# A change to a kernel

A Trainium2 kernel in Tile. Each change is traced through the code before it is run; then its result is given, and at the end why.

## The inputs

From the reference program:

~~~python
kernel_name = 'mk_conv_preact_d2_conv_nhwc32_825e79'
~~~

The reference program's inputs, by name, type and shape:

~~~text
x: float32 [16, 256, 32, 32]
L0_conv_pos_embedding: float32 [1, 1024, 256]
L0_conv_w_qkv: float32 [256, 384]
L0_conv_w_out: float32 [128, 256]
L0_conv_b_out: float32 [256]
L0_conv_w_ff1: float32 [256, 128]
L0_conv_b_ff1: float32 [128]
L0_conv_w_ff2: float32 [128, 256]
L0_conv_b_ff2: float32 [256]
L0_conv_g1: float32 [256]
L0_conv_beta1: float32 [256]
L0_conv_g2: float32 [256]
L0_conv_beta2: float32 [256]
L1_conv_rel_h: float32 [1, 256, 1, 32]
L1_conv_rel_w: float32 [1, 256, 32, 1]
L1_conv_gate_w: float32 [256, 256, 3]
L1_conv_gate_b: float32 [256]
L1_conv_in_proj_w: float32 [1024, 256]
L1_conv_conv_w: float32 [512, 1, 4]
L1_conv_conv_b: float32 [512]
L1_conv_x_proj_w: float32 [144, 512]
L1_conv_dt_proj_w: float32 [512, 16]
L1_conv_dt_proj_b: float32 [512]
L1_conv_A_log: float32 [512, 64]
L1_conv_D: float32 [512]
L1_conv_out_proj_w: float32 [256, 512]
~~~

## The kernel

This version passes the check below. Lines that stand in the diff are not repeated here, as marked.

~~~python
from contextlib import ExitStack
from itertools import chain
import concourse.bass as bass
import concourse.tile as tile
from concourse import mybir
from concourse._compat import with_exitstack
# ... lines 7 to 12 stand in the diff
PSUM = bass.MemoryType.PSUM
DRAM = bass.MemoryType.DRAM
P = 128
C = 256
KC = C // P
L = 1024
HL = 512
NG = 16
HEADS, DH = 4, 32
INNER = HEADS * DH
NJ = L // P
DI = 512
ND = DI // P
# ... lines 26 to 31 stand in the diff
    ("b_out", KC), ("b_ff2", KC), ("g1", KC), ("beta1", KC), ("g2", KC), ("beta2", KC),
    ("b_ff1", 1), ("conv_b", ND), ("dt_b", ND), ("D", ND),
    ("conv_w", ND * CONV), ("rel_h", KC * 32), ("rel_w", KC * 32), ("A_log", ND * NS),
):
    _COLS[_name] = (_n, _w)
    _n += _w
NV = _n
@with_exitstack
def attention_then_scan_kernel(
    ctx: ExitStack,
    tc: tile.TileContext,
    x: bass.AP,
    pos: bass.AP,
    w_qk: bass.AP,
    w_v: bass.AP,
    w_out: bass.AP,
    w_ff1: bass.AP,
    w_ff2: bass.AP,
    w_gate: bass.AP,
    w_in: bass.AP,
    w_x: bass.AP,
    w_dt: bass.AP,
    w_o: bass.AP,
    gate_bias: bass.AP,
    vecs: bass.AP,
    out: bass.AP,
):
    nc = tc.nc
    B = x.shape[0]
# ... lines 61 to 121 stand in the diff
        return wide.tile([P, L + 2 + CONV], F32, name=name, tag="wide")[:, :n]
    def hwork(name):
# ... lines 124 to 211 stand in the diff
                    nc.tensor.matmul(
# ... lines 213 to 223 stand in the diff
                    nc.tensor.matmul(
# ... lines 225 to 258 stand in the diff
                        i = hf * (NJ // 2) + c
# ... lines 260 to 342 stand in the diff
                for k in range(KC):
                    nc.tensor.matmul(
# ... lines 345 to 367 stand in the diff
                for d in range(ND):
                    nc.tensor.matmul(
# ... lines 370 to 496 stand in the diff
    import numpy as np
    import concourse.bacc as bacc
    from concourse.bass_utils import run_bass_kernel_spmd
    a0 = {k[8:]: np.asarray(v) for k, v in inputs.items() if k.startswith("L0_conv_")}
    a1 = {k[8:]: np.asarray(v) for k, v in inputs.items() if k.startswith("L1_conv_")}
    x = np.asarray(inputs["x"])
    B = x.shape[0]
    def by_part(v, k):
        return v.reshape(k, P, -1).transpose(1, 0, 2).reshape(P, -1)
    qkv = a0["w_qkv"].reshape(C, 3, HEADS, DH)
    parts = {
        "b_out": by_part(a0["b_out"], KC), "b_ff2": by_part(a0["b_ff2"], KC),
        "g1": by_part(a0["g1"], KC), "beta1": by_part(a0["beta1"], KC),
        "g2": by_part(a0["g2"], KC), "beta2": by_part(a0["beta2"], KC),
        "b_ff1": by_part(a0["b_ff1"], 1),
        "conv_b": by_part(a1["conv_b"], ND), "dt_b": by_part(a1["dt_proj_b"], ND),
        "D": by_part(a1["D"], ND), "conv_w": by_part(a1["conv_w"], ND),
        "rel_h": by_part(a1["rel_h"], KC), "rel_w": by_part(a1["rel_w"], KC),
        "A_log": by_part(a1["A_log"], ND),
    }
    arrays = {
        "x": x.reshape(B, C, L),
        "pos": a0["pos_embedding"][0].T,
        "w_qk": qkv[:, :2].transpose(0, 2, 1, 3).reshape(C, 2 * INNER),
        "w_v": qkv[:, 2].reshape(C, INNER),
        "w_out": a0["w_out"],
        "w_ff1": a0["w_ff1"],
        "w_ff2": a0["w_ff2"],
        "w_gate": a1["gate_w"].transpose(1, 2, 0),
        "w_in": a1["in_proj_w"].T,
        "w_x": a1["x_proj_w"].T,
        "w_dt": a1["dt_proj_w"].T,
        "w_o": a1["out_proj_w"].T,
        "gate_bias": a1["gate_b"][None],
        "vecs": np.concatenate([parts[n] for n in _COLS], axis=1),
    }
    arrays = {f"in_{k}_dram": np.ascontiguousarray(v) for k, v in arrays.items()}
    nc = bacc.Bacc("TRN2", target_bir_lowering=False, num_devices=1)
    args = [
        nc.dram_tensor(k, v.shape, mybir.dt.from_np(v.dtype), kind="ExternalInput").ap()
        for k, v in arrays.items()
    ]
    args.append(nc.dram_tensor("out_0_dram", (B, C, L), F32, kind="ExternalOutput").ap())
    with tile.TileContext(nc) as tc:
        attention_then_scan_kernel(tc, *args)
    r = run_bass_kernel_spmd(nc, [arrays], core_ids=[0])
    return r.results[0]["out_0_dram"].reshape(x.shape)
~~~

## The check

Each version is built for the chip and then run in the instruction-level simulator with its race detector on. The run must end, and the outputs must be finite and agree with the reference within bounds. A version can fail by a data race, a semaphore race, a deadlock, NaN or inf, wrong values, a read of memory that it has not written, or a refusal by the build. The simulator fills memory that was never written with NaN and refuses most reads of bytes that still belong to an earlier tile. Tile gives a tile its slot at its first write; tiles of one tag take their slots in the order in which the code first writes them, while other ready work may be reordered; a deadlock over slots is found when the kernel is built.

## Change 1, to the kernel above

~~~diff
--- before.py
+++ after.py
@@ -7,6 +7,7 @@
 from concourse.bass import ds, ts
 from concourse.masks import make_identity
 F32 = mybir.dt.float32
+BF16 = mybir.dt.bfloat16
 AF = mybir.ActivationFunctionType
 ALU = mybir.AluOpType
 AX = mybir.AxisListType
@@ -26,6 +27,10 @@
 NS = 64
 RANK = 16
 CONV = 4
+TB = 256
+NT = L // TB
+SLOTS = 32
+UNITS = ND * NT * 2 * 8
 _COLS = {}
 _n = 0
 for _name, _w in (
@@ -61,61 +66,21 @@
     def pool(name, bufs, **kw):
         return ctx.enter_context(tc.tile_pool(name=name, bufs=bufs, **kw))
     const = pool("const", 1)
-    xres = pool("xres", 2)
-    xpads = pool("xpads", 2)
-    wide = pool("wide", 10)
-    upool = pool("upool", 2 * ND)
-    dtp = pool("dtp", 1)
-    dels = pool("dels", 2)
+    wts = pool("wts", 1)
+    wide = pool("wide", 8)
     half = pool("half", 4)
-    ptp = pool("ptp", 3)
+    pcp = pool("pcp", 2)
+    ptp = pool("ptp", 4)
     small = pool("small", 2)
-    scan = pool("scan", 2)
-    bcd = pool("bcd", 2, space=DRAM)
-    mm = pool("mm", 3, space=PSUM)
+    dutp = pool("dutp", 5)
+    blk = pool("blk", 2)
+    hst = pool("hst", 1)
+    dram = pool("dram", 2, space=DRAM)
+    dram1 = pool("dram1", 1, space=DRAM)
+    aps = pool("aps", 4, space=PSUM)
+    yps = pool("yps", 1, space=PSUM)
     accp = pool("accp", 1, space=PSUM)
-    yps = pool("yps", 1, space=PSUM)
-    vec = const.tile([P, NV], F32, name="vec")
-    nc.sync.dma_start(vec, vecs)
-    def col(name, i=0, n=1):
-        o, w = _COLS[name]
-        assert i + n <= w
-        return vec[:, o + i : o + i + n]
-    def weight(name, src, k):
-        t = const.tile([P, k, src.shape[-1]], F32, name=name)
-        nc.sync.dma_start(t, src.rearrange("(k p) e -> p k e", p=P))
-        return t
-    wqk_s = weight("wqk_s", w_qk, KC)
-    wv_s = weight("wv_s", w_v, KC)
-    wout_s = weight("wout_s", w_out, 1)
-    wff1_s = weight("wff1_s", w_ff1, KC)
-    wff2_s = weight("wff2_s", w_ff2, 1)
-    win_s = weight("win_s", w_in, KC)
-    wx_s = weight("wx_s", w_x, ND)
-    wo_s = weight("wo_s", w_o, ND)
-    wg_s = const.tile([P, KC, 3, C], F32, name="wg_s")
-    nc.sync.dma_start(wg_s, w_gate.rearrange("(k p) t o -> p k t o", p=P))
-    wdt_s = const.tile([RANK, DI], F32, name="wdt_s")
-    nc.sync.dma_start(wdt_s, w_dt)
-    gate_b = const.tile([P, HL], F32, name="gate_b")
-    for q in range(2):
-        nc.sync.dma_start(gate_b[:, ts(q, C)], gate_bias.partition_broadcast(P))
-    ident = const.tile([P, P], F32, name="ident")
-    make_identity(nc, ident)
-    fold = const.tile([P, 2, P], F32, name="fold")
-    nc.vector.memset(fold, 0.0)
-    for i in range(2):
-        for j in range(2):
-            nc.vector.tensor_copy(
-                fold[ts(j, 64), i, ts(i, 64)], ident[ts(j, 64), ts(j, 64)]
-            )
-    avg = const.tile([P, P], F32, name="avg")
-    nc.vector.memset(avg, 1.0 / C)
-    eps = const.tile([P, 1], F32, name="eps")
-    nc.vector.memset(eps, 1e-5)
-    a_neg = const.tile([P, ND * NS], F32, name="a_neg")
-    nc.scalar.activation(a_neg, col("A_log", 0, ND * NS), AF.Exp)
-    nc.vector.tensor_scalar(a_neg, a_neg, -1.0, None, ALU.mult)
+    mm = pool("mm", 2, space=PSUM)
     def psum(name, dims=P):
         return mm.tile([P, HL], F32, name=name, tag="mm")[:dims]
     def work(name, n=L):
@@ -124,88 +89,178 @@
         return half.tile([P, HL], F32, name=name, tag="half")
     def hs(h):
         return ts(h, HL)
+    vec = const.tile([P, NV], F32, name="vec")
+    nc.sync.dma_start(vec, vecs)
+    def col(name, i=0, n=1):
+        o, w = _COLS[name]
+        assert i + n <= w
+        return vec[:, o + i : o + i + n]
+    gate_b = const.tile([P, HL], F32, name="gate_b")
+    for q in range(2):
+        nc.sync.dma_start(gate_b[:, ts(q, C)], gate_bias.partition_broadcast(P))
+    ident = const.tile([P, P], F32, name="ident")
+    make_identity(nc, ident)
+    avg = const.tile([P, P], F32, name="avg")
+    nc.vector.memset(avg, 1.0 / C)
+    eps = const.tile([P, 1], F32, name="eps")
+    nc.vector.memset(eps, 1e-5)
+    cwh = const.tile([P, ND * CONV], F32, name="cwh")
+    nc.vector.tensor_scalar(cwh, col("conv_w", 0, ND * CONV), 0.5, None, ALU.mult)
+    cbh = const.tile([P, ND], F32, name="cbh")
+    nc.vector.tensor_scalar(cbh, col("conv_b", 0, ND), 0.5, None, ALU.mult)
+    a_neg = work("a_neg", ND * NS)
+    nc.scalar.activation(a_neg, col("A_log", 0, ND * NS), AF.Exp)
+    nc.vector.tensor_scalar(a_neg, a_neg, -1.0, None, ALU.mult)
+    acol = const.tile([P, DI // 2], F32, name="acol")
+    for k in range(ND):
+        ps = psum("acol_ps")
+        for j in range(2):
+            nc.tensor.matmul(
+                ps[ts(j, NS), :64], a_neg[:, ts(k, NS)], ident[:, j:P:2], start=True, stop=True
+            )
+        nc.scalar.copy(acol[:, ts(k, 64)], ps[:, :64])
+    pick = const.tile([96, 16, 2, NS], BF16, name="pick")
+    for p in range(3):
+        r = ts(p, 32)
+        v = ident[r, r].rearrange("p (i j) -> p i j", j=2)
+        nc.vector.tensor_copy(pick[r], v.unsqueeze(3).to_broadcast([32, 16, 2, NS]))
+    par = const.tile([P, 2], F32, name="par")
+    turn = const.tile([P, 32], F32, name="turn")
+    grid = ident.rearrange("p (g r) -> p g r", g=4)
+    for j in range(2):
+        nc.vector.tensor_reduce(par[:, j : j + 1], grid[:, :, j:16:2], AX.XY, ALU.add)
+    nc.vector.tensor_tensor(
+        turn.rearrange("p (g c) -> p g c", g=4), grid[:, :, 0:16:2], grid[:, :, 1:16:2], ALU.add
+    )
+    rel = dram1.tile([C, L], F32, name="rel", tag="rel")
+    for k in range(KC):
+        t = work("rel_s").rearrange("p (i j) -> p i j", j=32)
+        rh = col("rel_h", 32 * k, 32).unsqueeze(1).to_broadcast([P, 32, 32])
+        rw = col("rel_w", 32 * k, 32).unsqueeze(2).to_broadcast([P, 32, 32])
+        nc.vector.tensor_copy(t, rh)
+        nc.vector.tensor_tensor(t, t, rw, ALU.add)
+        nc.sync.dma_start(rel[ts(k, P), :], t)
+    def weights(*specs):
+        w = wts.tile([P, 4672], F32, name="w", tag="w")
+        at, views = 0, []
+        for src, k in specs:
+            n = src.shape[-1]
+            if k == 0:
+                v = w[: src.shape[0], at : at + n]
+                nc.sync.dma_start(v, src)
+                at += n
+            else:
+                v = w[:, at : at + k * n].rearrange("p (k e) -> p k e", k=k)
+                nc.sync.dma_start(v, src.rearrange("(k p) e -> p k e", p=P))
+                at += k * n
+            views.append(v)
+        return views
     def grouped(ap):
         return ap.rearrange("p (h g t) -> p h g t", g=NG, t=2)
     def over_group(s):
         return s.unsqueeze(1).unsqueeze(3).to_broadcast([P, L // (2 * NG), NG, 2])
     def group_norm(src, dst):
-        def mean_of(parts, name):
-            s = small.tile([P, KC, NG], F32, name=f"{name}_s", tag=f"{name}_s")
-            for k in range(KC):
-                view = parts[k].rearrange("p (h g t) -> p g h t", g=NG, t=2)
-                nc.vector.tensor_reduce(s[:, k, :], view, AX.XY, ALU.add)
+        def sum_of(part, s, k):
+            view = part.rearrange("p (h g t) -> p g h t", g=NG, t=2)
+            nc.vector.tensor_reduce(s[:, k, :], view, AX.XY, ALU.add)
+        def mean_of(s, name):
             m = psum(f"{name}_ps")[:, :NG]
             for k in range(KC):
                 nc.tensor.matmul(m, avg, s[:, k, :], start=(k == 0), stop=(k == KC - 1))
             return m
         per = C / (C * L / NG)
-        m = mean_of(src, "gn_m")
-        mean = small.tile([P, NG], F32, name="gn_mean", tag="gn_mean")
-        nc.vector.tensor_scalar(mean, m, per, None, ALU.mult)
-        yield
-        sq = []
+        s = small.tile([P, KC, NG], F32, name="gn_s", tag="gn_s")
         for k in range(KC):
-            nc.vector.tensor_tensor(
-                grouped(dst[k]), grouped(src[k]), over_group(mean), ALU.subtract
-            )
+            sum_of(src[k], s, k)
+            yield
+        m = mean_of(s, "gn_m")
+        yield
+        nc.vector.tensor_scalar(m, m, per, None, ALU.mult)
+        s = small.tile([P, KC, NG], F32, name="gn_q", tag="gn_s")
+        for k in range(KC):
+            nc.vector.tensor_tensor(grouped(dst[k]), grouped(src[k]), over_group(m), ALU.subtract)
+            yield
             q = work("gn_sq")
             nc.scalar.activation(q, dst[k], AF.Square)
-            sq.append(q)
-            yield
-        v = mean_of(sq, "gn_v")
-        rstd = small.tile([P, NG], F32, name="gn_rstd", tag="gn_rstd")
-        nc.scalar.activation(rstd, v, AF.Ln, bias=eps, scale=per)
-        nc.scalar.activation(rstd, rstd, AF.Exp, scale=-0.5)
+            yield
+            sum_of(q, s, k)
+            yield
+        v = mean_of(s, "gn_v")
+        yield
+        nc.scalar.activation(v, v, AF.Ln, bias=eps, scale=per)
+        nc.scalar.activation(v, v, AF.Exp, scale=-0.5)
         yield
         for k in range(KC):
-            nc.vector.tensor_tensor(
-                grouped(dst[k]), grouped(dst[k]), over_group(rstd), ALU.mult
-            )
+            nc.vector.tensor_tensor(grouped(dst[k]), grouped(dst[k]), over_group(v), ALU.mult)
             yield
     def layer_norm(src, dst, g, b):
+        vs = []
         for h in range(2):
             m = psum("ln_m")
             for k in range(KC):
                 nc.tensor.matmul(m, avg, src[k][:, hs(h)], start=(k == 0), stop=(k == KC - 1))
-            v = psum("ln_v")
+            yield
+            qs = []
             for k in range(KC):
                 d = dst[k][:, hs(h)]
                 nc.vector.tensor_tensor(d, src[k][:, hs(h)], m, ALU.subtract)
+            yield
+            for k in range(KC):
                 q = hwork("ln_sq")
-                nc.scalar.activation(q, d, AF.Square)
-                nc.tensor.matmul(v, avg, q, start=(k == 0), stop=(k == KC - 1))
-            r = hwork("ln_r")
-            nc.scalar.activation(r, v, AF.Ln, bias=eps)
-            nc.scalar.activation(r, r, AF.Exp, scale=-0.5)
-            yield
+                nc.scalar.activation(q, dst[k][:, hs(h)], AF.Square)
+                qs.append(q)
+            yield
+            v = psum("ln_v")
+            for k in range(KC):
+                nc.tensor.matmul(v, avg, qs[k], start=(k == 0), stop=(k == KC - 1))
+            vs.append(v)
+            yield
+        for v in vs:
+            nc.scalar.activation(v, v, AF.Ln, bias=eps)
+        for v in vs:
+            nc.scalar.activation(v, v, AF.Exp, scale=-0.5)
+        yield
+        for h in range(2):
             for k in range(KC):
                 d = dst[k][:, hs(h)]
-                nc.vector.scalar_tensor_tensor(d, d, col(g, k), r, ALU.mult, ALU.mult)
-                nc.vector.tensor_scalar(d, d, col(b, k), None, ALU.add)
+                nc.vector.tensor_tensor(d, d, vs[h], ALU.mult)
+            yield
+        for h in range(2):
+            for k in range(KC):
+                d = dst[k][:, hs(h)]
+                nc.scalar.activation(d, d, AF.Identity, bias=col(b, k), scale=col(g, k))
             yield
     state = [dict() for _ in range(B)]
+    def load_x(b, src):
+        xs = []
+        for k in range(KC):
+            t = work("xs")
+            nc.sync.dma_start(t, src[ts(k, P), :])
+            xs.append(t)
+        return xs
+    def store(dst, tiles):
+        for k, t in enumerate(tiles):
+            nc.sync.dma_start(dst[ts(k, P), :], t)
     def attention_layer(b):
-        X = xres.tile([P, KC, L], F32, name="X", tag="X")
-        state[b]["X"] = X
-        nc.gpsimd.dma_start(X, x[b].rearrange("(k p) l -> p k l", p=P))
-        tok = []
-        for k in range(KC):
-            t = work("tok")
-            nc.gpsimd.dma_start(t, pos[ts(k, P), :])
-            tok.append(t)
-        yield
-        xs = [X[:, k, :] for k in range(KC)]
+        wqk_s, wv_s, wout_s, wff1_s, wff2_s = weights(
+            (w_qk, KC), (w_v, KC), (w_out, 1), (w_ff1, KC), (w_ff2, 1)
+        )
+        xs = load_x(b, x[b])
+        tok = load_x(b, pos)
+        yield
         gn = [work("gn") for _ in range(KC)]
         yield from group_norm(xs, gn)
         for k in range(KC):
             nc.vector.tensor_tensor(tok[k], tok[k], gn[k], ALU.add)
-        yield
+            yield
+        kept = dram.tile([C, L], F32, name="kept", tag="kept")
+        store(kept, tok)
         xn = [work("xn") for _ in range(KC)]
         yield from layer_norm(tok, xn, "g1", "beta1")
         vv = []
         for g in range(2):
             t = work("vv").rearrange("p (j h e) -> p j h e", j=NJ // 2, h=HEADS)
-            nc.gpsimd.memset(t[:, :, :, DH:], 1.0)
+            nc.vector.memset(t[:, :, :, DH:], 1.0)
             ps = psum("v_ps").rearrange("p (j e) -> p j e", j=NJ // 2)
             for j in range(NJ // 2):
                 for k in range(KC):
@@ -213,11 +268,13 @@
                         ps[:, j, :], xn[k][:, ts(g * (NJ // 2) + j, P)], wv_s[:, k, :],
                         start=(k == 0), stop=(k == KC - 1),
                     )
+            yield
             nc.scalar.copy(t[:, :, :, :DH], ps.rearrange("p j (h d) -> p j h d", h=HEADS))
             vv.append(t)
-            yield
         def query_key(pair):
             qa, ka = work("qa"), work("ka")
+            for e in range(2):
+                nc.vector.memset(ka[2 * DH * e + DH : 2 * DH * e + DH + 1], 1.0)
             for hf in range(2):
                 ps = psum("qk_ps")
                 for k in range(KC):
@@ -225,34 +282,40 @@
                         ps, wqk_s[:, k, ts(pair, P)], xn[k][:, hs(hf)],
                         start=(k == 0), stop=(k == KC - 1),
                     )
+                yield
                 for e in range(2):
                     o = 2 * DH * e
                     nc.scalar.activation(
                         qa[o : o + DH, hs(hf)], ps[o : o + DH], AF.Copy, scale=DH**-0.5
                     )
                     nc.scalar.copy(ka[o : o + DH, hs(hf)], ps[o + DH : o + 2 * DH])
-            for e in range(2):
-                nc.gpsimd.memset(ka[2 * DH * e + DH : 2 * DH * e + DH + 1], 1.0)
+            yield
             return qa, ka
         ao = sums = None
         for pair in range(HEADS // 2):
-            qa, ka = query_key(pair)
-            yield
+            qa, ka = yield from query_key(pair)
             mx = small.tile([P, 2, NJ, 2], F32, name="mx", tag="mx")
+            waiting = []
+            def maxima():
+                for s, e, c, hf in waiting:
+                    nc.vector.tensor_reduce(mx[:, e, c, hf : hf + 1], s, AX.X, ALU.max)
+                waiting.clear()
             for c in range(NJ):
                 for hf in range(2):
+                    maxima()
                     for e in range(2):
                         r = ds(2 * DH * e, DH)
                         s = psum("s_ps")
-                        nc.tensor.matmul(
-                            s, qa[r, ts(c, P)], ka[r, hs(hf)], start=True, stop=True
-                        )
-                        nc.vector.tensor_reduce(mx[:, e, c, hf : hf + 1], s, AX.X, ALU.max)
+                        nc.tensor.matmul(s, qa[r, ts(c, P)], ka[r, hs(hf)], start=True, stop=True)
+                        waiting.append((s, e, c, hf))
                     yield
+            maxima()
             neg = small.tile([P, 2, NJ], F32, name="neg", tag="neg")
             nc.vector.tensor_reduce(neg, mx, AX.X, ALU.max, negate=True)
+            yield
             for e in range(2):
                 o = 2 * DH * e + DH
+                rows = []
                 for hf in range(2):
                     row = psum("row_ps", 1)
                     for c in range(NJ // 2):
@@ -260,83 +323,154 @@
                         nc.tensor.matmul(
                             row[:, ts(c, P)], neg[:, e, i : i + 1], ident, start=True, stop=True
                         )
-                    nc.scalar.copy(qa[o : o + 1, hs(hf)], row)
-            yield
+                    rows.append(row)
+                yield
+                for hf in range(2):
+                    nc.scalar.copy(qa[o : o + 1, hs(hf)], rows[hf])
+                yield
             if pair == 0:
                 ao, sums = work("ao"), work("sums")
             for hf in range(2):
                 av = accp.tile([P, HL], F32, name="av", tag="av")
-                for j in range(NJ):
-                    pts = []
-                    for e in range(2):
-                        r = ds(2 * DH * e, DH + 1)
-                        s = psum("st_ps")
-                        nc.tensor.matmul(
-                            s, ka[r, ts(j, P)], qa[r, hs(hf)], start=True, stop=True
-                        )
-                        pt = ptp.tile([P, HL], F32, name="pt", tag="pt")
-                        nc.scalar.activation(pt, s, AF.Exp)
-                        pts.append(pt)
+                pts = []
+                def values(j):
                     for e in range(2):
                         nc.tensor.matmul(
                             av[ts(e, 2 * DH)],
                             vv[j // (NJ // 2)][:, j % (NJ // 2), 2 * pair + e, :], pts[e],
                             start=(j == 0), stop=(j == NJ - 1),
                         )
+                    pts.clear()
+                for j in range(NJ):
+                    if pts:
+                        values(j - 1)
+                    for e in range(2):
+                        r = ds(2 * DH * e, DH + 1)
+                        s = psum("st_ps")
+                        nc.tensor.matmul(s, ka[r, ts(j, P)], qa[r, hs(hf)], start=True, stop=True)
+                        pt = ptp.tile([P, HL], F32, name="pt", tag="pt")
+                        nc.scalar.activation(pt, s, AF.Exp)
+                        pts.append(pt)
                     yield
+                values(NJ - 1)
+                yield
                 for e in range(2):
                     h, o = 2 * pair + e, 2 * DH * e
                     nc.scalar.copy(ao[ts(h, DH), hs(hf)], av[o : o + DH])
                     nc.scalar.copy(sums[ts(h, DH), hs(hf)], av[o + DH : o + 2 * DH])
-            yield
+                yield
+        tok = load_x(b, kept)
         for hf in range(2):
             nc.vector.reciprocal(sums[:, hs(hf)], sums[:, hs(hf)])
+            yield
             nc.vector.tensor_tensor(ao[:, hs(hf)], ao[:, hs(hf)], sums[:, hs(hf)], ALU.mult)
+            yield
+        for hf in range(2):
+            outs = []
             for k in range(KC):
                 ps = psum("o_ps")
                 nc.tensor.matmul(ps, wout_s[:, 0, ts(k, P)], ao[:, hs(hf)], start=True, stop=True)
+                outs.append(ps)
+            yield
+            for k in range(KC):
                 t = tok[k][:, hs(hf)]
-                nc.vector.scalar_tensor_tensor(t, ps, col("b_out", k), t, ALU.add, ALU.add)
-            yield
+                nc.vector.scalar_tensor_tensor(t, outs[k], col("b_out", k), t, ALU.add, ALU.add)
+            yield
+        xs = load_x(b, x[b])
         xn = [work("xn2") for _ in range(KC)]
         yield from layer_norm(tok, xn, "g2", "beta2")
         for k in range(KC):
-            nc.gpsimd.tensor_tensor(xs[k], xs[k], tok[k], ALU.add)
+            nc.vector.tensor_tensor(xs[k], xs[k], tok[k], ALU.add)
+            yield
         hdn = work("hdn")
+        f1 = []
         for hf in range(2):
             ps = psum("f1_ps")
             for k in range(KC):
                 nc.tensor.matmul(
                     ps, wff1_s[:, k, :], xn[k][:, hs(hf)], start=(k == 0), stop=(k == KC - 1)
                 )
-            nc.scalar.activation(hdn[:, hs(hf)], ps, AF.Gelu, bias=col("b_ff1"))
+            f1.append(ps)
+            yield
         for hf in range(2):
+            nc.scalar.activation(hdn[:, hs(hf)], f1[hf], AF.Gelu, bias=col("b_ff1"))
+        yield
+        for hf in range(2):
+            outs = []
             for k in range(KC):
                 ps = psum("f2_ps")
                 nc.tensor.matmul(ps, wff2_s[:, 0, ts(k, P)], hdn[:, hs(hf)], start=True, stop=True)
+                outs.append(ps)
+            yield
+            for k in range(KC):
                 t = xs[k][:, hs(hf)]
-                nc.vector.scalar_tensor_tensor(t, ps, col("b_ff2", k), t, ALU.add, ALU.add)
-            yield
+                nc.vector.scalar_tensor_tensor(t, outs[k], col("b_ff2", k), t, ALU.add, ALU.add)
+            yield
+        state[b]["xs"] = xs
+        xr = dram.tile([C, L], F32, name="xr", tag="xr")
+        state[b]["xr"] = xr
+        store(xr, xs)
     def scan_inputs(b):
-        X = state[b]["X"]
-        xp = xpads.tile([P, KC, L + 2], F32, name="xp", tag="xp")
-        state[b]["xp"] = xp
-        nc.gpsimd.memset(xp[:, :, 0:1], 0.0)
-        nc.gpsimd.memset(xp[:, :, L + 1 : L + 2], 0.0)
-        body = [xp[:, k, 1 : L + 1] for k in range(KC)]
-        yield from group_norm([X[:, k, :] for k in range(KC)], body)
+        st = state[b]
+        wx_s, win_s, wdt_s, wg_s = weights(
+            (w_x, ND), (w_in, KC), (w_dt, 0), (w_gate.rearrange("c t o -> c (t o)"), KC)
+        )
+        wg_s = wg_s.rearrange("p k (t o) -> p k t o", t=3)
+        xs = st.pop("xs")
+        xp = [work("xp", L + 2) for _ in range(KC)]
+        body = [t[:, 1 : L + 1] for t in xp]
+        for t in xp:
+            nc.vector.memset(t[:, 0:1], 0.0)
+            nc.vector.memset(t[:, L + 1 : L + 2], 0.0)
+        yield from group_norm(xs, body)
+        del xs
+        rels = load_x(b, rel)
+        yield
+        yield
         for k in range(KC):
-            v = body[k].rearrange("p (i j) -> p i j", j=32)
-            rh = col("rel_h", 32 * k, 32).unsqueeze(1).to_broadcast([P, 32, 32])
-            rw = col("rel_w", 32 * k, 32).unsqueeze(2).to_broadcast([P, 32, 32])
-            nc.vector.tensor_tensor(v, v, rh, ALU.add)
-            nc.vector.tensor_tensor(v, v, rw, ALU.add)
-            yield
+            nc.vector.tensor_tensor(body[k], body[k], rels[k], ALU.add)
+            yield
+        del rels
+        zs = dram.tile([DI, L], F32, name="zs", tag="zs")
+        for d in range(ND):
+            z = work("z")
+            for hf in range(2):
+                ps = psum("z_ps")
+                for k in range(KC):
+                    nc.tensor.matmul(
+                        ps, win_s[:, k, ds(DI + d * P, P)], body[k][:, hs(hf)],
+                        start=(k == 0), stop=(k == KC - 1),
+                    )
+                yield
+                t = hwork("z_t")
+                nc.scalar.activation(t, ps, AF.Tanh, scale=0.5)
+                yield
+                nc.vector.scalar_tensor_tensor(z[:, hs(hf)], t, 1.0, ps, ALU.add, ALU.mult)
+            nc.sync.dma_start(zs[ts(d, P), :], z)
+        gs = dram.tile([C, L], F32, name="gs", tag="gs")
+        for o in range(KC):
+            g = work("g")
+            for hf in range(2):
+                ps = psum("g_ps")
+                for q in range(2):
+                    first = o * HL + hf * 2 + q
+                    for i in range(3 * KC):
+                        k, t = divmod(i, 3)
+                        nc.tensor.matmul(
+                            ps[:, ts(q, C)], xp[k][:, ds(first + t, P, 4)], wg_s[:, k, t, :],
+                            start=(i == 0), stop=(i == 3 * KC - 1),
+                        )
+                    yield
+                nc.vector.tensor_tensor(ps, ps, gate_b, ALU.add)
+                yield
+                nc.scalar.activation(g[:, hs(hf)], ps, AF.Tanh, scale=0.5)
+            nc.sync.dma_start(gs[ts(o, P), :], g)
         us = []
+        ud = dram.tile([DI, L], F32, name="ud", tag="ud")
         for d in range(ND):
             up = work("up", L + CONV - 1)
-            nc.gpsimd.memset(up[:, : CONV - 1], 0.0)
-            u = upool.tile([P, L], F32, name="u", tag="u")
+            nc.vector.memset(up[:, : CONV - 1], 0.0)
+            u = work("u")
             last = d * CONV + CONV - 1
             for hf in range(2):
                 ps = psum("u_ps")
@@ -345,23 +479,27 @@
                         ps, win_s[:, k, ts(d, P)], body[k][:, hs(hf)],
                         start=(k == 0), stop=(k == KC - 1),
                     )
+                yield
                 nc.scalar.copy(up[:, ds(CONV - 1 + hf * HL, HL)], ps)
                 nc.scalar.activation(
                     u[:, hs(hf)], ps, AF.Identity,
-                    bias=col("conv_b", d), scale=col("conv_w", last),
+                    bias=cbh[:, d : d + 1], scale=cwh[:, last : last + 1],
                 )
-            yield
+                yield
             for t in range(CONV - 1):
+                i = d * CONV + t
                 nc.vector.scalar_tensor_tensor(
-                    u, up[:, t : t + L], col("conv_w", d * CONV + t), u, ALU.mult, ALU.add
+                    u, up[:, t : t + L], cwh[:, i : i + 1], u, ALU.mult, ALU.add
                 )
+                yield
+            nc.scalar.activation(up[:, :L], u, AF.Tanh)
+            yield
+            nc.vector.scalar_tensor_tensor(u, up[:, :L], 1.0, u, ALU.add, ALU.mult)
             us.append(u)
             yield
-        for u in us:
-            nc.scalar.activation(u, u, AF.Silu)
-        yield
-        dt = dtp.tile([RANK, L], F32, name="dt", tag="dt")
-        bc = work("bc")
+            nc.sync.dma_start(ud[ts(d, P), :], u)
+        del xp, body
+        dt, bc = work("dt"), work("bc")
         for hf in range(2):
             for dst, lo, n in ((dt, 0, RANK), (bc, RANK, 2 * NS)):
                 ps = psum("x_ps", n)
@@ -370,127 +508,268 @@
                         ps, wx_s[:, d, lo : lo + n], us[d][:, hs(hf)],
                         start=(d == 0), stop=(d == ND - 1),
                     )
-                nc.scalar.copy(dst[:, hs(hf)], ps)
-            yield
-        rows = bcd.tile([2 * NS, L], F32, name="rows", tag="rows")
-        nc.gpsimd.dma_start(rows, bc)
-        state[b].update(us=us, dt=dt, rows=rows)
-        yield
-    def deltas(b, d):
-        delta = dels.tile([P, L], F32, name="delta", tag="delta", bufs=1)
-        for hf in range(2):
-            ps = psum("d_ps")
-            nc.tensor.matmul(
-                ps, wdt_s[:, ts(d, P)], state[b]["dt"][:, hs(hf)], start=True, stop=True
-            )
-            o = delta[:, hs(hf)]
-            e, s, l = hwork("sp_e"), hwork("sp_s"), hwork("sp_l")
-            nc.scalar.activation(e, ps, AF.Abs, bias=col("dt_b", d))
-            nc.scalar.activation(e, e, AF.Exp, scale=-1.0)
-            nc.vector.tensor_scalar(s, e, 1.0, None, ALU.add)
-            nc.scalar.activation(l, s, AF.Ln)
-            nc.vector.scalar_tensor_tensor(e, s, 1.0, e, ALU.subtract, ALU.subtract)
-            nc.vector.tensor_tensor(l, l, e, ALU.subtract)
-            nc.scalar.activation(o, ps, AF.Relu, bias=col("dt_b", d))
-            nc.vector.tensor_tensor(o, o, l, ALU.add)
-        du = dels.tile([P, L], F32, name="du", tag="du", bufs=1)
-        nc.vector.tensor_tensor(du, delta, state[b]["us"][d], ALU.mult)
-        return delta, du
-    def scan_layer(b, side):
-        us, rows = state[b]["us"], state[b]["rows"]
+                yield
+                nc.scalar.copy(dst[:n, hs(hf)], ps)
+        rows = dram.tile([2 * NS, L], F32, name="rows", tag="rows")
+        yield
+        nc.sync.dma_start(rows, bc)
+        dps = dram.tile([ND * 3 * P, L], BF16, name="dps", tag="dps")
+        dus = dram.tile([ND * NT * P, TB], F32, name="dus", tag="dus")
+        dpv = dps.rearrange("(k p q) t -> k q p t", p=3, q=P)
+        duv = dus.rearrange("(k t h m r) c -> k h r m t c", k=ND, t=NT, h=2, r=4)
         for d in range(ND):
-            delta, du = deltas(b, d)
-            y4 = [yps.tile([P, 2, HL], F32, name="y", tag=f"y{i}") for i in range(2)]
-            hhs = []
-            for n in range(NS):
-                bt = scan.tile([P, L], F32, name="bt", tag="bt")
-                ct = scan.tile([P, L], F32, name="ct", tag="ct")
-                nc.sync.dma_start(bt, rows[n : n + 1].partition_broadcast(P))
-                nc.sync.dma_start(ct, rows[NS + n : NS + n + 1].partition_broadcast(P))
-                da = scan.tile([P, L], F32, name="da", tag="da")
-                at = d * NS + n
-                nc.scalar.activation(da, delta, AF.Exp, scale=a_neg[:, at : at + 1])
-                hh = scan.tile([P, L], F32, name="hh", tag="hh", bufs=4)
-                nc.vector.tensor_tensor(hh, du, bt, ALU.mult)
-                nc.vector.tensor_tensor_scan(hh, da, hh, 0.0, ALU.mult, ALU.add)
-                nc.vector.tensor_tensor(hh, hh, ct, ALU.mult)
-                hhs.append(hh)
-                if n % 2 == 0:
-                    continue
-                for hf in range(2):
-                    for j in range(2):
-                        for i in range(2):
-                            nc.tensor.matmul(
-                                y4[i][ts(j, 64), hf, :], ident[ts(i, 64), ts(i, 64)],
-                                hhs[j][ts(i, 64), hs(hf)],
-                                start=(n == 1), stop=(n == NS - 1),
-                            )
-                hhs = []
-                next(side, None)
+            delta = work("delta")
+            pss = []
             for hf in range(2):
-                y = psum("y_ps")
-                for i in range(2):
-                    t = hwork("yq")
-                    nc.scalar.copy(t, y4[i][:, hf, :])
-                    nc.tensor.matmul(y, fold[:, i, :], t, start=(i == 0), stop=(i == 1))
-                u = us[d][:, hs(hf)]
-                nc.vector.scalar_tensor_tensor(u, u, col("D", d), y, ALU.mult, ALU.add)
+                ps = psum("d_ps")
+                nc.tensor.matmul(ps, wdt_s[:, ts(d, P)], dt[:RANK, hs(hf)], start=True, stop=True)
+                pss.append(ps)
+            yield
+            es = [hwork("sp_e") for _ in range(2)]
+            for e, ps in zip(es, pss):
+                nc.scalar.activation(e, ps, AF.Abs, bias=col("dt_b", d))
+                nc.scalar.activation(e, e, AF.Exp, scale=-1.0)
+                nc.scalar.activation(ps, ps, AF.Relu, bias=col("dt_b", d))
+            yield
+            ss = [hwork("sp_s") for _ in range(2)]
+            for s, e in zip(ss, es):
+                nc.vector.tensor_scalar(s, e, 1.0, None, ALU.add)
+                nc.vector.scalar_tensor_tensor(e, s, 1.0, e, ALU.subtract, ALU.subtract)
+            yield
+            for s in ss:
+                nc.scalar.activation(s, s, AF.Ln)
+            yield
             for hf in range(2):
-                ps = psum("z_ps")
-                for k in range(KC):
-                    nc.tensor.matmul(
-                        ps, win_s[:, k, ds(DI + d * P, P)],
-                        state[b]["xp"][:, k, ds(1 + hf * HL, HL)],
-                        start=(k == 0), stop=(k == KC - 1),
+                nc.vector.tensor_tensor(ss[hf], ss[hf], es[hf], ALU.subtract)
+                nc.vector.tensor_tensor(delta[:, hs(hf)], ss[hf], pss[hf], ALU.add)
+                yield
+            del es, ss, pss
+            du = work("du")
+            nc.vector.tensor_tensor(du, delta, us[d], ALU.mult)
+            yield
+            for hh in range(2):
+                for r in range(4):
+                    at = 64 * hh + 16 * r
+                    nc.sync.dma_start(
+                        duv[d, hh, r], du[at : at + 16].rearrange("m (t c) -> m t c", t=NT)
                     )
-                z = hwork("z")
-                nc.scalar.activation(z, ps, AF.Silu)
-                u = us[d][:, hs(hf)]
-                nc.vector.tensor_tensor(u, u, z, ALU.mult)
+            for hf in range(2):
+                pc = pcp.tile([P, 3, HL], BF16, name="pc", tag="pc")
+                o = delta[:, hs(hf)]
+                nc.scalar.copy(pc[:, 0, :], o)
+                yield
+                nc.vector.tensor_tensor(o, o, pc[:, 0, :], ALU.subtract)
+                yield
+                nc.scalar.copy(pc[:, 1, :], o)
+                yield
+                nc.vector.tensor_tensor(pc[:, 2, :], o, pc[:, 1, :], ALU.subtract)
+                yield
+                nc.sync.dma_start(dpv[d][:, :, hs(hf)], pc)
+        st.update(zs=zs, gs=gs, ud=ud, rows=rows, dps=dps, dus=dus)
+        st["ys"] = dram.tile([DI, L], F32, name="ys", tag="ys")
+        yield
     def gate_and_store(b):
         st = state[b]
+        (wo_s,) = weights((w_o, ND))
+        ys = []
+        for d in range(ND):
+            t = work("y")
+            nc.sync.dma_start(t, st["ys"][ts(d, P), :])
+            ys.append(t)
+        gs, xs = load_x(b, st["gs"]), load_x(b, st["xr"])
+        yield
+        yield
         for o in range(KC):
             for hf in range(2):
-                ps = psum("g_ps")
-                for q in range(2):
-                    first = o * HL + hf * 2 + q
-                    for i in range(3 * KC):
-                        k, t = divmod(i, 3)
-                        nc.tensor.matmul(
-                            ps[:, ts(q, C)], st["xp"][:, k, ds(first + t, P, 4)], wg_s[:, k, t, :],
-                            start=(i == 0), stop=(i == 3 * KC - 1),
-                        )
-                g = hwork("g")
-                nc.vector.tensor_tensor(g, ps, gate_b, ALU.add)
-                nc.scalar.activation(g, g, AF.Sigmoid)
                 ps = psum("m_ps")
                 for q in range(2):
                     first = o * HL + hf * 2 + q
                     for d in range(ND):
                         nc.tensor.matmul(
-                            ps[:, ts(q, C)], st["us"][d][:, ds(first, P, 4)], wo_s[:, d, :],
+                            ps[:, ts(q, C)], ys[d][:, ds(first, P, 4)], wo_s[:, d, :],
                             start=(d == 0), stop=(d == ND - 1),
                         )
-                nc.vector.tensor_tensor(g, g, ps, ALU.mult)
-                t = st["X"][:, o, hs(hf)]
-                nc.gpsimd.tensor_tensor(t, t, g, ALU.add)
-                yield
-            nc.gpsimd.dma_start(out[b, ts(o, P), :], st["X"][:, o, :])
+                    yield
+                g = gs[o][:, hs(hf)]
+                nc.vector.scalar_tensor_tensor(g, g, 1.0, ps, ALU.add, ALU.mult)
+                t = xs[o][:, hs(hf)]
+                nc.vector.scalar_tensor_tensor(t, g, 0.25, t, ALU.mult, ALU.add)
+                yield
+            nc.sync.dma_start(out[b, ts(o, P), :], xs[o])
         st.clear()
+    units = [
+        (b, k, t, h, i)
+        for b in range(B) for k in range(ND) for t in range(NT) for h in range(2) for i in range(8)
+    ]
+    blocks, loaded, decays = {}, {}, {}
+    now = {}
+    def load(n):
+        b, k, t, h, i = units[n]
+        st = state[b]
+        if (h, i) == (0, 0):
+            pieces = blk.tile([96, ND, TB], BF16, name="pieces", tag="pieces")
+            for p in range(3):
+                nc.sync.dma_start(
+                    pieces[ts(p, 32)],
+                    st["dps"][ds((3 * k + p) * P, P), ts(t, TB)].rearrange("(r q) t -> q r t", q=32),
+                )
+            bt = blk.tile([P, TB], F32, name="bt", tag="bt")
+            ct = blk.tile([P, TB], F32, name="ct", tag="ct")
+            for j in range(2):
+                nc.sync.dma_start(bt[ts(j, NS)], st["rows"][:NS, ts(t, TB)])
+                nc.sync.dma_start(ct[ts(j, NS)], st["rows"][NS:, ts(t, TB)])
+            blocks[b, k, t] = {"pieces": pieces, "bt": bt, "ct": ct}
+        if (h, i) == (1, 4):
+            u = blk.tile([P, TB], F32, name="u_y", tag="u_y")
+            z = blk.tile([P, TB], F32, name="z_y", tag="z_y")
+            nc.sync.dma_start(u, st["ud"][ts(k, P), ts(t, TB)])
+            nc.sync.dma_start(z, st["zs"][ts(k, P), ts(t, TB)])
+            blocks[b, k, t].update(u=u, z=z)
+        du = dutp.tile([P, 4, TB], F32, name="dub", tag="dub")
+        src = st["dus"].rearrange(
+            "(k t h i j r) c -> k t h i j (r c)", k=ND, t=NT, h=2, i=8, j=2
+        )[k, t, h, i]
+        for j in range(2):
+            nc.sync.dma_start(
+                du[ts(j, NS)].rearrange("p r c -> p (r c)"), src[j : j + 1].partition_broadcast(NS)
+            )
+        loaded[n] = du
+    def inputs(n):
+        b, k, t, h, i = units[n]
+        bt = blocks[b, k, t]["bt"].unsqueeze(1).to_broadcast([P, 2, TB])
+        for r in range(2):
+            v = loaded[n][:, ts(r, 2), :]
+            nc.gpsimd.tensor_tensor(v, v, bt, ALU.mult)
+    def decay(n):
+        b, k, t, h, i = units[n]
+        pieces = blocks[b, k, t]["pieces"]
+        decays[n] = []
+        for r in range(2):
+            a = aps.tile([P, 2, TB], F32, name="a", tag="a")
+            for e in range(2):
+                w = pick[:, 8 * e + i].rearrange("p j n -> p (j n)")
+                nc.tensor.matmul(a[:, e, :], w, pieces[:, 2 * h + r, :], start=True, stop=True)
+            decays[n].append(a)
+        for r in range(2):
+            for e in range(2):
+                q = 64 * k + 32 * h + 16 * r + 8 * e + i
+                a = decays[n][r][:, e, :]
+                nc.scalar.activation(a, a, AF.Exp, scale=acol[:, q : q + 1])
+    def scan(n):
+        b, k, t, h, i = units[n]
+        if (t, i) == (0, 0):
+            now["h", h] = hst.tile([P, SLOTS, TB], F32, name=f"h{h}", tag=f"h{h}")
+        hbuf = now["h", h]
+        for r in range(2):
+            for e in range(2):
+                s = 16 * r + 8 * e + i
+                hh = hbuf[:, s, :]
+                first = hbuf[:, s, TB - 1 : TB] if t else 0.0
+                nc.vector.tensor_tensor_scan(
+                    hh, decays[n][r][:, e, :], loaded[n][:, 2 * r + e, :], first, ALU.mult, ALU.add
+                )
+        del decays[n], loaded[n]
+    def spread_c(b, k, t):
+        if (k, t) == (0, 0):
+            now["cd"] = hst.tile([P, TB // 8, P], F32, name="cd", tag="cd")
+            nc.gpsimd.memset(now["cd"], 0.0)
+        cd = now["cd"]
+        ct = blocks[b, k, t]["ct"].rearrange("p (a c) -> p a c", c=8)
+        for j in range(2):
+            nc.scalar.copy(cd[ts(j, NS), :, j : j + 127 : 18], ct[ts(j, NS)])
+    def outputs(b, k, t, h):
+        if (t, h) == (0, 0):
+            now["yb"] = yps.tile([P, HL], F32, name="yb", tag="yb")
+            nc.vector.memset(now["yb"][:, :TB], 0.0)
+        cd, yb, hbuf = now["cd"], now["yb"], now["h", h]
+        def sums(s):
+            for c in range(8):
+                for g in range(4):
+                    at = 32 * s + 8 * g + c
+                    nc.tensor.matmul(
+                        yb[32 * g : 32 * g + 16, ts(s, SLOTS)],
+                        cd[:, at // 8, ts(at % 8, 16)], hbuf[:, :, at],
+                        start=(c == 0), stop=(c == 7),
+                    )
+        for s in range(5):
+            sums(s)
+            yield
+        sums(5)
+        sums(6)
+        yield
+        sums(7)
+        y2 = blk.tile([P, 2 * TB], F32, name="y2", tag="y2")
+        for j in range(2):
+            nc.scalar.activation(
+                y2[:, j : 2 * TB : 2], yb[:, :TB], AF.Identity, scale=par[:, j : j + 1]
+            )
+        yield
+        own = ts(h, 64)
+        for s in range(8):
+            nc.tensor.matmul(
+                yb[own, ds(TB + 32 * s, 32)], y2[:, ts(s, 64)], turn, start=True, stop=True
+            )
+        yield
+        u, z = blocks[b, k, t]["u"], blocks[b, k, t]["z"]
+        nc.vector.scalar_tensor_tensor(
+            u[own], u[own], col("D", k)[own], yb[own, TB:], ALU.mult, ALU.add
+        )
+        if h == 1:
+            nc.vector.tensor_tensor(u, u, z, ALU.mult)
+            nc.sync.dma_start(state[b]["ys"][ts(k, P), ts(t, TB)], u)
+            del blocks[b, k, t]
     def prepare(b):
         return chain(attention_layer(b), scan_inputs(b))
-    for _ in prepare(0):
+    steps = sum(1 for _ in prepare(0))
+    AHEAD = 4
+    for n in range(AHEAD):
+        load(n)
+    for n in range(2):
+        inputs(n)
+        decay(n)
+    running = []
+    side, left = iter(()), 0.0
+    for n, (b, k, t, h, i) in enumerate(units):
+        at = n % UNITS
+        if at == 0:
+            parts, total = [], 0
+            if b > 0:
+                parts.append(gate_and_store(b - 1))
+                total += 15
+            if b + 1 < B:
+                parts.append(prepare(b + 1))
+                total += steps
+            side = chain(*parts)
+            rate, due = total / (UNITS - 22), 0.0
+        if at == UNITS - AHEAD:
+            for _ in side:
+                pass
+        if n + AHEAD < len(units):
+            load(n + AHEAD)
+        if n + 2 < len(units):
+            inputs(n + 2)
+        for g in list(running):
+            if next(g, g) is g:
+                running.remove(g)
+        if i == 0 and n > 0:
+            g = outputs(*units[n - 1][:4])
+            next(g)
+            running.append(g)
+        if (h, i) == (0, 7):
+            spread_c(b, k, t)
+        if at >= 12:
+            due += rate
+            while due >= 1.0:
+                next(side, None)
+                due -= 1.0
+        scan(n)
+        if n + 2 < len(units):
+            decay(n + 2)
+    for g in running:
+        for _ in g:
+            pass
+    for _ in outputs(*units[-1][:4]):
         pass
-    for b in range(B):
-        parts = []
-        if b > 0:
-            parts.append(gate_and_store(b - 1))
-        if b + 1 < B:
-            parts.append(prepare(b + 1))
-        side = chain(*parts)
-        scan_layer(b, side)
-        for _ in side:
-            pass
     for _ in gate_and_store(B - 1):
         pass
 def kernel(**inputs):
~~~

### Trace

1. The diff in order.
 - Constants: TB=256, NT=4, SLOTS=32, UNITS=256, BF16.
 - Pools: `wts` 1, `wide` 8, `pcp` 2, `ptp` 4, `dutp` 5, `blk` 2, `hst` 1, DRAM pools; PSUM `aps` 4, `yps` 1, `accp` 1, `mm` 2.
 - Setup: `cwh`, `cbh`, `acol`, `pick`, `par`, `turn`, DRAM `rel`; weights packed in one tile `w`.
 - Norms and attention: PSUM results held across yields; `kept` and `xr` spill to DRAM.
 - `scan_inputs`: tanh forms of SiLU and sigmoid; `zs`, `gs`, `ud`, `rows`, `dps`, `dus` in DRAM.
 - Scan: units with `load`, `inputs`, `decay`, `scan`, `spread_c`, `outputs`.
 - Driver: lookahead 4, side generator, drain.

2. Space. PSUM: 4+1+1+2 = 8 banks, each tile 2 KiB. It fits exactly. SBUF bytes per partition: const about 10208, `wts` 18688, `wide` 8×4128 = 33024, `half` 8192, `pcp` 6144, `ptp` 8192, `small` 640, `dutp` 20480, `blk` 16384, `hst` 2×32768+16384 = 81920. The sum is 203872, against about 212,800 usable: about 8,900 to spare.

3. Does `weights` overflow 4672? Scan: 4·144 + 2·1024 + 512 + 2·768 = 4672, exact. Attention: 512+256+256+256+256 = 1536. Gate: 1024. Each packing is last read before the next is first written in the code.

4. Can `mm` with two slots lock? `layer_norm` takes m0, v0, m1, v1, with v0 held until after v1. When v1 is written, v0 is live but m1 has been read by both subtracts, so v1 takes m1's slot from the free pool. In attention `maxima()` reads both waiting scores before two new ones. `rows`, `outs`, `f1`, `pss` hold two and take no third. Closed.

5. `wide`, eight slots. First norm: xs 2, tok 2, gn 2, square 1 = 7. Pair 0: xn 2, vv 2, qa, ka, ao, sums = 8; pair 1's ka is first written after the last read of the old one. Conv: xp 2, us 4, up 1 = 7. Deltas: us 4, dt, bc, delta, du = 8, and bc leaves with its DMA. Gate: ys 4, gs 2, xs 2 = 8. `half`: es 2, ss 2 = 4. `ptp`: two live plus two new, after `values(j - 1)` in the code. No cycle.

6. `dutp`: iteration n loads n+4 while n..n+3 live, five; n−1 was scanned earlier. `aps`: units 0 and 1 take four tiles; `decay(n + 2)` follows `scan(n)`, which frees two. Closed.

7. Channel mapping. `pieces[:, 2 * h + r]` with `pick[:, 8 * e + i]` gives channel 64h+32r+16e+2i+j. `acol` column 64k+32h+16r+8e+i holds `a_neg` row 2m+j, the same channel. `duv` stores channel 64h+16r'+m at row 4m+r'; `load` reads m=2i+j, and `2 * r + e` is r'. All agree. The three bf16 pieces sum in fp32 PSUM back to nearly all of delta.

8. `outputs`. For c=3, `spread_c` fills positions 54+j, which are 16·3+6+j: row 2c+j of the 16-column slice. Token 32s+8g+c uses `cd[:, at // 8, ts(at % 8, 16)]`. The four g groups are open together in one bank; does a start in one clear another? Outputs begin at 0, 32, 64, 96, and the Trainium skill's PSUM page says the region cleared is bank × written quadrants, so each is independent. Rows 16–31 of each quadrant are read by the y2 activation; the memset of `yb[:, :TB]` wrote zeros, and `par` is zero there. `turn` column 8g+c sums both parities; `y2` column 64s+2·slot+j becomes partition 2·slot+j. Channel and token are right.

9. Reuse times. A generator made at i=0 yields eight times, through i=7, and ends at the next i=0 before its successor is made. `sums(7)` is issued at i=6; `spread_c` rewrites `cd` at i=7, afterwards. `hbuf` of h is rewritten at the next t, eight units after its generator began, so its sums at i=6 precede. At t=0 the new `h` tile is named in `scan`, while a running generator already holds its own `hbuf`. The new `yb` is written after the old generator's final read in the running loop. `u_y` loads at iteration (1,0), and the h=0 generator reads it at the following i=0.

10. Scan operands: decay in PSUM, input in SBUF, one PSUM tensor only. `first` is the last element of the row being overwritten: is it lost? It is the initial operand, taken at the start, and the element is replaced last. The earlier write is ordered by dependencies. In the scan code GpSimd touches only `loaded`, `bt` and `cd`, all SBUF.

11. Image boundary. At at=252 the side is drained before `load` touches the next image. The last `outputs` of the old image writes `ys` at at=8; the side starts at 12, so `gate_and_store` reads them after. `state` is cleared later still. Gate for b−1 precedes prepare for b+1.

12. Values. `zs` = 2·silu(z), `gs` is tanh of half the biased sum, (g+1)=2·sigmoid; the factor 0.25 restores both. Halved conv coefficients with (tanh+1)·u give silu. Gate reads reach 517+508 = 1025 < 1026. Agreed.

13. Operand shapes. The DMA of `t` [P,32,32] into `rel[ts(k, P), :]` [P,1024] has equal element counts and order but different rank. Whether the builder insists on rank is not printed and the Trainium skill does not say; a small risk remains. `partition_broadcast` on `[1, n]` slices is used as in the earlier version, and the duv and pieces views match in shape. Among compute instructions, bf16 is written by elementwise copies and subtracts only, to SBUF, with no reduction.

14. Weighing. No slot cycle, unordered reuse or index error is left. The riskiest new access is the four concurrent accumulation groups in `yb`, closed by `yb[32 * g : 32 * g + 16, ts(s, SLOTS)]`, one quadrant each. The rank difference in step 13 is the main doubt. A pass is expected.

Verdict before the run: it passes the check (chance of passing: 77 in 100).

### Result

The version passed the check. It also gave the right result on a Trainium2 chip.

## Why change 1 passed

A near version produced NaN or inf:

~~~text
output 0 (16, 256, 32, 32): relative error nan (under 2e-2 is asked for); farthest at (14, 128, 0, 0): nan for -2.4657113552093506; 131072 of 4194304 elements are not finite
~~~

From that version to this one:

~~~diff
--- before.py
+++ after.py
@@ -721,7 +721,4 @@
     def prepare(b):
         return chain(attention_layer(b), scan_inputs(b))
-    def pause(n):
-        for _ in range(n):
-            yield
     steps = sum(1 for _ in prepare(0))
     AHEAD = 4
@@ -739,5 +736,5 @@
             if b > 0:
                 parts.append(gate_and_store(b - 1))
-                total += 14
+                total += 15
             if b + 1 < B:
                 parts.append(prepare(b + 1))
@@ -745,8 +742,8 @@
             side = chain(*parts)
             rate, due = total / (UNITS - 22), 0.0
+        if at == UNITS - AHEAD:
+            for _ in side:
+                pass
         if n + AHEAD < len(units):
-            if at == UNITS - AHEAD:
-                for _ in side:
-                    pass
             load(n + AHEAD)
         if n + 2 < len(units):
~~~

The easiest place to break is the end of the last image, where the side work is only `gate_and_store` of image 14. That generator yields 2 + 4 × 3 = 14 times. After the 14th yield comes the store `nc.sync.dma_start(out[b, ts(o, P), :], xs[o])` for o = 1, so 15 calls of `next` are needed.

The near version set `total += 14`. Its rate was 14/234, and the 244 units from at = 12 to 255 give about 14.6, so 14 calls. Its drain stood under `if n + AHEAD < len(units):`. For the last image at = `UNITS - AHEAD` makes that sum equal to `len(units)`, so the drain was skipped. Channels 128 to 255 of image 14 were never stored: 128 × 1024 = 131072 elements, as the message counts, with (14, 128, 0, 0) among them. For earlier images `prepare(b + 1)` follows in the same chain, so a 15th `next` comes and runs the store.

Here the drain stands outside the guard and runs for every image. `total += 15` alone also gives 15 calls: 240 × 15/234 is about 15.4 before at = 252. Which of the two suffices alone is not run. The rule, that a generator's tail after its last yield needs one more `next`, comes from the code; that memory never written is filled with NaN comes from the check. The near version on a chip is not run.

The trace in hindsight. The recounts agree: 203872 bytes with about 8,900 spare, 4672 weight columns, eight yields of `outputs`, and a last gate column of 1025. Steps 4 to 9 closed the slot, index and accumulation risks. Step 11 came nearest to the fragile place with "At at=252 the side is drained before `load` touches the next image", but it tested only the handover to a next image. It did not count the yields of `gate_and_store` or ask whether the drain also runs for the last image, where nothing is loaded. The result settles the doubt in step 13: the build took the DMA of `t` into `rel[ts(k, P), :]` despite the rank difference.

To carry over. When stores sit in a generator that is advanced at a computed rate, count the `next` calls it needs, including the one for code after its last yield, and check that the final drain also runs on the last image, where the lookahead guard is false.
